# Finer-grained pipelining of the conditioning stage by 128-row chunk, bias loading through the PE, and regrouped residual loads and stores

A Trainium2 kernel in raw Bass, reviewed for correctness before it was run.

## The reference

~~~python
import numpy as np
import jax
import jax.numpy as jnp
def _softmax(x, axis=-1):
    return jax.nn.softmax(x, axis=axis)
def _gelu(x):
    return jax.nn.gelu(x, approximate=True)
def _silu(x):
    return jax.nn.silu(x)
def _sigmoid(x):
    return jax.nn.sigmoid(x)
def _layernorm(x, axis=-1, eps=1e-05):
    m = jnp.mean(x, axis=axis, keepdims=True)
    v = jnp.var(x, axis=axis, keepdims=True)
    return (x - m) / jnp.sqrt(v + eps)
def _scatter_add(tgt, idx, src, axis=0):
    return tgt.at[idx].add(src)
def _segment_sum(src, seg, n):
    return jax.ops.segment_sum(src, seg, n)
kernel_name = 'mk_adaln_ffn_d1_seqx_r8_f71a4a'
def setup_inputs(seed: int=0):
    np.random.seed(seed)
    _w = jnp.asarray
    def _rec_inputs():
        import jax
        import jax.numpy as jnp
        _rk = jax.random.key(seed)
        x = -8.015e-05 + 0.9999 * jax.random.normal(jax.random.fold_in(_rk, 1), (128, 32, 256), jnp.float32)
        _lenS = 32 - jax.random.randint(jax.random.fold_in(_rk, 7), (128,), 0, max(1, 32 // 4) + 1, jnp.int32)
        _lenS2 = 32 - jax.random.randint(jax.random.fold_in(_rk, 8), (128,), 0, max(1, 32 // 4) + 1, jnp.int32)
        cond_1024 = 0.00191187 + 0.999416 * jax.random.normal(jax.random.fold_in(_rk, 11), (128, 128), jnp.float32)
        return (x, cond_1024)
    x, cond_1024 = _rec_inputs()
    def _L0_cond_setup():
        import jax, jax.numpy as jnp
        import numpy as np
        B, N, V_DIM, Q_DIM = (32, 100, 256, 128)
        key = jax.random.key(seed)
        k1, k2, k3, k4 = jax.random.split(key, 4)
        v = jax.random.normal(k1, (B, N, V_DIM), dtype=jnp.float32)
        q = jax.random.normal(k2, (B, Q_DIM), dtype=jnp.float32)
        W3 = jax.random.normal(k3, (Q_DIM, V_DIM), dtype=jnp.float32) * (1.0 / np.sqrt(Q_DIM))
        b3 = jnp.zeros((V_DIM,), dtype=jnp.float32)
        W2 = jax.random.normal(k4, (V_DIM, V_DIM), dtype=jnp.float32) * (1.0 / np.sqrt(V_DIM))
        b2 = jnp.zeros((V_DIM,), dtype=jnp.float32)
        return {'v': v, 'q': q, 'W3': W3, 'b3': b3, 'W2': W2, 'b2': b2}
    _L0_cond_all = _L0_cond_setup()
    _L0_cond_in = {k: v for k, v in _L0_cond_all.items() if k in ('W3', 'b3', 'W2', 'b2')}
    del _L0_cond_all
    def _L0_ffn_setup():
        import jax, jax.numpy as jnp
        import numpy as np
        D_MODEL = 256
        HIDDEN = int(2 * D_MODEL * 4 / 3)
        def ternary_quant(w):
            s = jnp.mean(jnp.abs(w))
            q = jnp.clip(jnp.round(w / s), -1.0, 1.0) * s
            return w + jax.lax.stop_gradient(q - w)
        key = jax.random.key(seed)
        k0, k1, k2, k3 = jax.random.split(key, 4)
        x = jax.random.normal(k0, (4, 512, D_MODEL), dtype=jnp.float32)
        std_in = 1.0 / np.sqrt(D_MODEL)
        std_h = 1.0 / np.sqrt(HIDDEN)
        w1 = jax.random.uniform(k1, (HIDDEN, D_MODEL), jnp.float32, -std_in, std_in)
        w3 = jax.random.uniform(k2, (HIDDEN, D_MODEL), jnp.float32, -std_in, std_in)
        w2 = jax.random.uniform(k3, (D_MODEL, HIDDEN), jnp.float32, -std_h, std_h)
        return {'x': x, 'w1': w1, 'w3': w3, 'w2': w2}
    _L0_ffn_all = _L0_ffn_setup()
    _L0_ffn_in = {k: v for k, v in _L0_ffn_all.items() if k in ('w1', 'w3', 'w2')}
    del _L0_ffn_all
    return {'x': x, 'cond_1024': cond_1024, 'L0_cond_W3': _L0_cond_in['W3'], 'L0_cond_b3': _L0_cond_in['b3'], 'L0_cond_W2': _L0_cond_in['W2'], 'L0_cond_b2': _L0_cond_in['b2'], 'L0_ffn_w1': _L0_ffn_in['w1'], 'L0_ffn_w3': _L0_ffn_in['w3'], 'L0_ffn_w2': _L0_ffn_in['w2']}
def reference(x, cond_1024, L0_cond_W3, L0_cond_b3, L0_cond_W2, L0_cond_b2, L0_ffn_w1, L0_ffn_w3, L0_ffn_w2):
    import jax
    import jax.numpy as jnp
    def _L0_cond_ref(v, q, W3, b3, W2, b2):
        import jax, jax.numpy as jnp
        import numpy as np
        B, N, V_DIM, Q_DIM = (32, 100, 256, 128)
        q_emb = jax.nn.relu(q @ W3 + b3)
        n = v.shape[1]
        v_sum = jnp.sum(v, axis=1, keepdims=True)
        x = (n * v + v_sum) * q_emb[:, None, :]
        return jax.nn.relu(x @ W2 + b2)
    def _L0_ffn_ref(x, w1, w3, w2):
        import jax, jax.numpy as jnp
        import numpy as np
        D_MODEL = 256
        HIDDEN = int(2 * D_MODEL * 4 / 3)
        def ternary_quant(w):
            s = jnp.mean(jnp.abs(w))
            q = jnp.clip(jnp.round(w / s), -1.0, 1.0) * s
            return w + jax.lax.stop_gradient(q - w)
        w1q = ternary_quant(w1)
        w3q = ternary_quant(w3)
        w2q = ternary_quant(w2)
        h1 = jnp.einsum('bsd,hd->bsh', x, w1q)
        h3 = jnp.einsum('bsd,hd->bsh', x, w3q)
        g = jax.nn.silu(h1) * h3
        return jnp.einsum('bsh,dh->bsd', g, w2q)
    x = x + _L0_ffn_ref(_L0_cond_ref(x, cond_1024, L0_cond_W3, L0_cond_b3, L0_cond_W2, L0_cond_b2), L0_ffn_w1, L0_ffn_w3, L0_ffn_w2)
    return x
_drawn_inputs = setup_inputs
def setup_inputs(seed=0):
    import zlib
    import numpy as np
    out = dict(_drawn_inputs(seed))
    spreads = {'L0_cond_b3': (0.0, 0.1), 'L0_cond_b2': (0.0, 0.8)}
    factors = {}
    for name, (base, spread) in spreads.items():
        noise = np.random.default_rng([zlib.crc32(name.encode()), seed]).standard_normal(out[name].shape)
        drawn = base * np.exp(spread * noise) if base else spread * noise
        out[name] = jnp.asarray(drawn.astype(out[name].dtype))
    for name, factor in factors.items():
        out[name] = (out[name] * factor).astype(out[name].dtype)
    return out
~~~

## The kernel before

This version passed the check below.

~~~python
from contextlib import ExitStack
import concourse.bass as bass
from concourse import mybir
F32 = mybir.dt.float32
F32R = mybir.dt.float32r
BF16 = mybir.dt.bfloat16
ALU = mybir.AluOpType
ACT = mybir.ActivationFunctionType
AX = mybir.AxisListType
P = 128
BANK = 512
def adaln_ternary_ffn_kernel(nc, x, cond, W3, b3, W2, b2, w1, w3, w2, out):
    B, S, D = x.shape
    Q = cond.shape[1]
    H = w1.shape[0]
    DC = D // P
    HC = H // P
    HR = H - HC * P
    HR2 = 64
    RM = HR2 + HR
    STEPS = HC + 1
    GT = BANK
    NG = B * S // GT
    GB = GT // S
    TT = GT // P
    W_COUNT = float(H * D)
    assert B == P and Q == P and HR <= 32 + 10 and 2 * HR <= P and NG == 8 and GT % S == 0
    x_v = x.rearrange("b s d -> (b s) d").rearrange("(g t p) d -> g p t d", t=TT, p=P)
    out_v = out.rearrange("b s d -> (b s) d").rearrange("(g t p) d -> g p t d", t=TT, p=P)
    with ExitStack() as ctx:
        def sb(name, shape, dt):
            return ctx.enter_context(nc.sbuf_tensor(name, shape, dt))
        def sem(name):
            return ctx.enter_context(nc.semaphore(name))
        cond_sb = sb("cond_sb", [P, Q], F32)
        condT = sb("condT", [P, B], F32)
        W3_sb = sb("W3_sb", [P, D], F32)
        W2_sb = sb("W2_sb", [P, DC, D], F32)
        b3_sb = sb("b3_sb", [P, DC], F32)
        b2_sb = sb("b2_sb", [P, DC], F32)
        qT = sb("qT", [P, NG, DC, GB], F32)
        w1_sb = sb("w1_sb", [P, STEPS, D], F32)
        w3_sb = sb("w3_sb", [P, STEPS, D], F32)
        w2_sb = sb("w2_sb", [P, DC, H], F32)
        w1_t = sb("w1_t", [P, STEPS, D], BF16)
        w3_t = sb("w3_t", [P, STEPS, D], BF16)
        w2_t = sb("w2_t", [P, DC, H], BF16)
        below = sb("below", [P, STEPS * D], BF16)
        abs_sums = sb("abs_sums", [P, 6], F32)
        scales = sb("scales", [P, 3], F32)
        limits = sb("limits", [P, 3], F32)
        neg_limits = sb("neg_limits", [P, 3], F32)
        inverse = sb("inverse", [P, 3], F32)
        checked = sb("checked", [P, 3], F32)
        out_scale = sb("out_scale", [P, 1], F32)
        T13 = sb("T13", [P, DC, 2 * HC * P + P], F32R)
        T2 = sb("T2", [P, STEPS, D], F32R)
        ident = sb("ident", [P, P], F32)
        ident16 = sb("ident16", [P, P], BF16)
        ones = sb("ones", [P, P], F32)
        xs = [sb(f"xs{u}", [P, TT, D], F32) for u in range(2)]
        vsum = [sb(f"vsum{u}", [P, DC, GB], F32) for u in range(2)]
        y = [sb(f"y{u}", [P, DC, GT], F32) for u in range(2)]
        x1 = [sb(f"x1{u}", [P, DC, GT], F32) for u in range(2)]
        ct = [sb(f"ct{u}", [P, DC, GT], F32) for u in range(2)]
        c_hi = sb("c_hi", [P, NG, DC, GT], F32R)
        c_lo = sb("c_lo", [P, NG, DC, GT], F32R)
        silu = [y[u][:, 0, :] for u in range(2)]
        gf = [y[0][:, 1, :], y[1][:, 1, :], x1[0][:, 0, :]]
        g_hi = [sb(f"g_hi{j}", [P, GT], F32R) for j in range(HC)]
        g_lo = [sb(f"g_lo{j}", [P, GT], F32R) for j in range(HC)]
        g_rest = sb("g_rest", [P, GT], F32R)
        xo = sb("xo", [P, NG, TT, D], F32)
        bank = ctx.enter_context(nc.psum_tensor("bank", [P, 8, BANK], F32))
        xT = [bank[:, 2 * u:2 * u + DC, :] for u in range(2)]
        z = [bank[:, 4 + c, :] for c in range(DC)]
        h1 = [bank[:, 2 * s, :] for s in range(3)]
        h3 = [bank[:, 2 * s + 1, :] for s in range(3)]
        o = [bank[:, 6 + b, :].rearrange("p (t d) -> p t d", t=2) for b in range(TT // 2)]
        condT_ps = bank[:, 4, 0:B]
        qT_ps = bank[:, 5, 0:DC * B].rearrange("p (c b) -> p c b", c=DC)
        sums_ps = bank[:, 6, 0:6]
        w_ps = [bank[:, 6 + b, :].bitcast(BF16) for b in range(2)]
        got_cond, got_W3, got_W2, got_b = sem("got_cond"), sem("got_W3"), sem("got_W2"), sem("got_b")
        got_w1, got_w3, got_w2 = sem("got_w1"), sem("got_w3"), sem("got_w2")
        got_xs = [sem(f"got_xs{u}") for u in range(2)]
        got_xo = sem("got_xo")
        stored = sem("stored")
        const_ready = sem("const_ready")
        zero_ready = sem("zero_ready")
        condT_done, condT_copied, q_done, q_ready = (sem("condT_done"), sem("condT_copied"), sem("q_done"),
                                                     sem("q_ready"))
        abs_done, sums_done, scale_step = sem("abs_done"), sem("sums_done"), sem("scale_step")
        below_done, ternary_done = sem("below_done"), sem("ternary_done")
        wT_done, wT_copied = sem("wT_done"), sem("wT_copied")
        xT_done = sem("xT_done")
        vsum_done = sem("vsum_done")
        y_done = sem("y_done")
        x1_done = sem("x1_done")
        z_done = sem("z_done")
        ct_done = sem("ct_done")
        c_hi_done = sem("c_hi_done")
        ct_free = sem("ct_free")
        h1_done, h3_done = sem("h1_done"), sem("h3_done")
        silu_done, g_done, g_hi_done, g_lo_done = sem("silu_done"), sem("g_done"), sem("g_hi_done"), sem("g_lo_done")
        o_done = [sem(f"o_done{b}") for b in range(2)]
        o_read = [sem(f"o_read{b}") for b in range(2)]
        block = ctx.enter_context(nc.Block())
        def group_batches(ap):
            return ap.rearrange("p c (b s) -> p (c b) s", s=S)
        def over_sequence(ap):
            return ap.unsqueeze(2).broadcast_to([P, DC * GB, S])
        def at(g):
            return g if isinstance(g, int) else bass.ds(g, 1)
        def group_of(tensor, g):
            return tensor[:, g] if isinstance(g, int) else \
                tensor[:, bass.ds(g, 1)].rearrange("p a c n -> p (a c) n")
        def rows_of(j):
            return slice(0, P) if j < HC else slice(0, HR)
        def later(g, j, by):
            return (g, j + by) if j + by < STEPS else (g + 1, j + by - STEPS)
        def h3_of(j):
            return h3[j % 3]
        @block.sync
        def _(sp):
            sp.sem_inc(ct_free, 2)
            sp.dma_start(cond_sb[:], cond).then_inc(got_cond, 16)
            sp.dma_start(W3_sb[:], W3).then_inc(got_W3, 16)
            sp.dma_start(xs[0][:], x_v[0]).then_inc(got_xs[0], 16)
            sp.dma_start(W2_sb[:], W2.rearrange("(c p) n -> p c n", p=P)).then_inc(got_W2, 16)
            sp.dma_start(xs[1][:], x_v[1]).then_inc(got_xs[1], 16)
            for w_sb, w, got in ((w1_sb, w1, got_w1), (w3_sb, w3, got_w3)):
                sp.dma_start(w_sb[:, 0:HC, :], w[0:HC * P, :].rearrange("(j p) d -> p j d", p=P)).then_inc(got, 16)
                sp.dma_start(w_sb[0:HR, HC, :], w[HC * P:H, :]).then_inc(got, 16)
            sp.dma_start(w2_sb[:], w2.rearrange("(c p) h -> p c h", p=P)).then_inc(got_w2, 16)
            with sp.Fori(0, NG // 2 - 1) as i:
                for u in range(2):
                    sp.wait_ge(xT_done, i * 2 + u + 1)
                    sp.dma_start(xs[u][:], x_v[bass.ds(i * 2 + u + 2, 1)].rearrange("a p t d -> p (a t) d")
                                 ).then_inc(got_xs[u], 16)
            for g in range(NG):
                sp.dma_start(xo[:, g], x_v[g]).then_inc(got_xo, 16)
            with sp.Fori(0, NG) as g:
                sp.wait_ge(o_read[0], g + 1)
                sp.wait_ge(o_read[1], g + 1)
                sp.dma_start(out_v[bass.ds(g, 1)].rearrange("a p t d -> p (a t) d"),
                             xo[:, bass.ds(g, 1)].rearrange("p a t d -> p (a t) d")).then_inc(stored, 16)
            sp.wait_ge(stored, 16 * NG)
        @block.gpsimd
        def _(pool):
            for c in range(DC):
                pool.dma_start(b3_sb[:, c:c + 1], b3[c * P:(c + 1) * P].rearrange("(p a) -> p a", a=1)).then_inc(got_b, 16)
                pool.dma_start(b2_sb[:, c:c + 1], b2[c * P:(c + 1) * P].rearrange("(p a) -> p a", a=1)).then_inc(got_b, 16)
            nc.gpsimd.memset(ident[:], 0.0).then_inc(const_ready, 1)
            pool.wait_ge(const_ready, 1)
            nc.gpsimd.affine_select(out=ident[:], in_=ident[:], compare_op=ALU.not_equal, fill=1.0, base=0,
                                    pattern=[[-1, P]], channel_multiplier=1).then_inc(const_ready, 1)
            pool.wait_ge(const_ready, 2)
            nc.gpsimd.tensor_copy(ident16[:], ident[:]).then_inc(const_ready, 1)
            nc.gpsimd.memset(ones[:], 1.0).then_inc(const_ready, 1)
            nc.gpsimd.memset(abs_sums[:], 0.0).then_inc(zero_ready, 1)
            nc.gpsimd.memset(T13[:, :, 2 * HC * P:].bitcast(F32), 0.0).then_inc(zero_ready, 1)
            nc.gpsimd.memset(T2[:, HC, :].bitcast(F32), 0.0).then_inc(zero_ready, 1)
            nc.gpsimd.memset(g_rest[:].bitcast(F32), 0.0).then_inc(zero_ready, 1)
            def scale_by_q(g, u):
                pool.wait_ge(y_done, g + 1)
                qg = group_of(qT, g)
                nc.gpsimd.tensor_tensor(group_batches(x1[u][:]), group_batches(y[u][:]),
                                        over_sequence(qg.rearrange("p c b -> p (c b)")), ALU.mult).then_inc(x1_done, 1)
            pool.wait_ge(q_ready, DC)
            with pool.Fori(0, NG // 2) as i:
                for u in range(2):
                    scale_by_q(i * 2 + u, u)
        @block.scalar
        def _(act):
            act.wait_ge(condT_done, 1)
            nc.scalar.copy(condT[:], condT_ps).then_inc(condT_copied, 1)
            act.wait_ge(got_b, 16 * 4)
            act.wait_ge(q_done, DC)
            for c in range(DC):
                nc.scalar.activation(qT[:, :, c, :], qT_ps[:, c, :].rearrange("p (g b) -> p g b", b=GB), ACT.Relu,
                                     bias=b3_sb[:, c:c + 1]).then_inc(q_ready, 1)
            act.wait_ge(zero_ready, 1)
            n = 0
            for k, (w_sb, got) in enumerate(((w1_sb, got_w1), (w3_sb, got_w3))):
                act.wait_ge(got, 32)
                for part, col in ((w_sb[:, 0:HC, :], 2 * k), (w_sb[0:HR, HC:STEPS, :], 2 * k + 1)):
                    rows = part.shape[0]
                    if n:
                        act.wait_ge(abs_done, n)
                    nc.scalar.activation(below[0:rows, 0:part.shape[1] * D].rearrange("p (j d) -> p j d", d=D), part,
                                         ACT.Abs, accum_out=abs_sums[0:rows, col:col + 1]).then_inc(abs_done, 1)
                    n += 1
            act.wait_ge(got_w2, 16)
            act.wait_ge(abs_done, n)
            nc.scalar.activation(below[:, 0:DC * H], w2_sb[:].rearrange("p c h -> p (c h)"), ACT.Abs,
                                 accum_out=abs_sums[:, 4:5]).then_inc(abs_done, 1)
            def relu_and_hi(g, u):
                act.wait_ge(ct_free, g + 1)
                for c in range(DC):
                    act.wait_ge(z_done, g * DC + c + 1)
                    nc.scalar.activation(ct[u][:, c, :], z[c], ACT.Relu, bias=b2_sb[:, c:c + 1]).then_inc(ct_done, 1)
                act.wait_ge(ct_done, g * DC + DC)
                nc.scalar.copy(group_of(c_hi, g), ct[u][:]).then_inc(c_hi_done, 1)
            with act.Fori(0, NG // 4) as i:
                for u in range(2):
                    relu_and_hi(i * 2 + u, u)
            for g in range(NG // 2, NG - 2):
                relu_and_hi(g, g % 2)
            act.wait_ge(zero_ready, 4)
            for k in range(2):
                act.wait_ge(wT_done, k + 1)
                for c in range(DC):
                    nc.scalar.copy(T13[:, c, k * HC * P:(k + 1) * HC * P], w_ps[c][:, 0:HC * P])
                    nc.scalar.copy(T13[:, c, 2 * HC * P + k * HR2:2 * HC * P + k * HR2 + HR],
                                   w_ps[c][:, HC * P:H]).then_inc(wT_copied, 1)
            for g in range(NG - 2, NG):
                relu_and_hi(g, g % 2)
            act.wait_ge(wT_done, 3)
            half = STEPS // 2
            nc.scalar.copy(T2[:, 0:half, :], w_ps[0][:, 0:half * D].rearrange("p (j d) -> p j d", d=D)
                           ).then_inc(wT_copied, 1)
            nc.scalar.copy(T2[:, half:HC, :], w_ps[1][:, 0:(HC - half) * D].rearrange("p (j d) -> p j d", d=D)
                           ).then_inc(wT_copied, 1)
            for row in (0, HR2):
                nc.scalar.copy(T2[row:row + HR, HC, :], w_ps[1][0:HR, (HC - half) * D:STEPS * D - half * D]
                               ).then_inc(wT_copied, 1)
            def silu_step(g, j):
                r = rows_of(j)
                act.wait_ge(h1_done, g * STEPS + j + 1)
                nc.scalar.activation(silu[j % 2][r], h1[j % 3][r], ACT.Silu, scale=checked[r, 0:1]
                                     ).then_inc(silu_done, 1)
            def hi_step(g, j):
                act.wait_ge(g_done, g * STEPS + j + 1)
                nc.scalar.copy(g_hi[j][:] if j < HC else g_rest[0:HR, :], gf[j % 3][rows_of(j)]).then_inc(g_hi_done, 1)
            act.wait_ge(scale_step, 5)
            silu_step(0, 0)
            with act.Fori(0, NG - 1) as g:
                for j in range(STEPS):
                    silu_step(*later(g, j, 1))
                    hi_step(g, j)
            for j in range(STEPS):
                if j + 1 < STEPS:
                    silu_step(NG - 1, j + 1)
                hi_step(NG - 1, j)
        @block.tensor
        def _(pe):
            pe.wait_ge(got_cond, 16)
            pe.wait_ge(const_ready, 4)
            pe.transpose(condT_ps, cond_sb[:], ident[:]).then_inc(condT_done, 1)
            pe.wait_ge(got_W3, 16)
            pe.wait_ge(condT_copied, 1)
            for c in range(DC):
                pe.matmul(qT_ps[:, c, :], W3_sb[:, c * P:(c + 1) * P], condT[:], start=True, stop=True
                          ).then_inc(q_done, 1)
            def transpose_x(u, load):
                pe.wait_ge(got_xs[u], load * 16 + 16)
                for c in range(DC):
                    for t in range(TT):
                        last = pe.transpose(xT[u][:, c, t * P:(t + 1) * P], xs[u][:, t, c * P:(c + 1) * P], ident[:])
                last.then_inc(xT_done, 1)
            def project_c(g, u):
                pe.wait_ge(x1_done, g + 1)
                pe.wait_ge(ct_done, g * DC)
                for c in range(DC):
                    for k in range(DC):
                        last = pe.matmul(z[c], W2_sb[:, k, c * P:(c + 1) * P], x1[u][:, k, :],
                                         start=(k == 0), stop=(k == DC - 1))
                    last.then_inc(z_done, 1)
            transpose_x(0, 0)
            transpose_x(1, 0)
            pe.wait_ge(abs_done, 5)
            pe.matmul(sums_ps[:, 0:5], ones[:], abs_sums[:, 0:5], start=True, stop=True).then_inc(sums_done, 1)
            pe.wait_ge(got_W2, 16)
            pe.wait_ge(q_ready, DC)
            with pe.Fori(0, NG // 4) as i:
                for u in range(2):
                    project_c(i * 2 + u, u)
                    pe.wait_ge(y_done, i * 2 + u + 1)
                    transpose_x(u, i + 1)
            for g in range(NG // 2, NG - 2):
                project_c(g, g % 2)
                pe.wait_ge(y_done, g + 1)
                transpose_x(g % 2, g // 2 + 1)
            def transpose_w(k, w_t):
                pe.wait_ge(ternary_done, k + 1)
                for c in range(DC):
                    pe.wait_ge(scale_step, 1) if k == 0 else pe.wait_ge(wT_copied, c + 1)
                    for j in range(STEPS):
                        rows = P if j < HC else HR
                        last = pe.transpose(w_ps[c][:, j * P:j * P + rows], w_t[0:rows, j, c * P:(c + 1) * P],
                                            ident16[0:rows, 0:rows])
                last.then_inc(wT_done, 1)
            transpose_w(0, w1_t)
            transpose_w(1, w3_t)
            project_c(NG - 2, 0)
            project_c(NG - 1, 1)
            pe.wait_ge(ternary_done, 3)
            pe.wait_ge(wT_copied, 2 * DC)
            half = STEPS // 2
            for j in range(STEPS):
                rows = P if j < HC else HR
                for c in range(DC):
                    last = pe.transpose(w_ps[j // half][0:rows, (j % half) * D + c * P:(j % half) * D + (c + 1) * P],
                                        w2_t[:, c, j * P:j * P + rows], ident16[:])
            last.then_inc(wT_done, 1)
            def hidden_step(g, j):
                w = P if j < HC else RM
                products = [(h1, j * P, h1_done), (h3, (HC + j) * P, h3_done)] if j < HC else \
                    [(h1, 2 * HC * P, h1_done)]
                passes = [(k, part) for k in range(DC) for part in (c_hi, c_lo)]
                for dst, col, done in products:
                    for i, (k, part) in enumerate(passes):
                        moving = part[:, at(g), k, :]
                        last = pe.matmul(dst[j % 3][0:w, :], T13[:, k, col:col + w], moving,
                                         start=(i == 0), stop=(i == len(passes) - 1))
                    last.then_inc(done, 1)
            def output_step(g, j):
                pe.wait_ge(g_lo_done, g * STEPS + j + 1)
                parts = [(g_hi[j], P), (g_lo[j], P)] if j < HC else [(g_rest, RM)]
                for b in range(TT // 2):
                    if j == 0:
                        pe.wait_ge(o_read[b], g)
                    for i, (part, rows) in enumerate(parts):
                        for t in range(2):
                            col = (2 * b + t) * P
                            last = pe.matmul(o[b][:, t, :], part[0:rows, col:col + P], T2[0:rows, j, :],
                                             start=(j == 0 and i == 0 and t == 0), stop=(j == HC),
                                             skip_group_check=True)
                    if j == HC:
                        last.then_inc(o_done[b], 1)
            pe.wait_ge(y_done, NG)
            pe.wait_ge(ct_done, NG * DC)
            pe.wait_ge(wT_copied, 2 * DC + 4)
            pe.wait_ge(ct_free, 2 + 1)
            hidden_step(0, 0)
            hidden_step(0, 1)
            with pe.Fori(0, NG - 1) as g:
                for j in range(STEPS):
                    if j == STEPS - 2:
                        pe.wait_ge(ct_free, g + 2 + 2)
                    pe.wait_ge(g_done, g * STEPS + j)
                    hidden_step(*later(g, j, 2))
                    output_step(g, j)
            for j in range(STEPS):
                if j + 2 < STEPS:
                    pe.wait_ge(g_done, (NG - 1) * STEPS + j)
                    hidden_step(NG - 1, j + 2)
                output_step(NG - 1, j)
        @block.vector
        def _(dve):
            def sum_and_add(g, u):
                dve.wait_ge(xT_done, g + 1)
                nc.vector.tensor_reduce(vsum[u][:].rearrange("p c b -> p (c b)"), group_batches(xT[u]), AX.X, ALU.add
                                        ).then_inc(vsum_done, 1)
                dve.wait_ge(vsum_done, g + 1)
                nc.vector.scalar_tensor_tensor(
                    out=group_batches(y[u][:]), in0=group_batches(xT[u]), scalar=float(S),
                    in1=over_sequence(vsum[u][:].rearrange("p c b -> p (c b)")), op0=ALU.mult, op1=ALU.add
                ).then_inc(y_done, 1)
            def lo_of_c(g, u):
                dve.wait_ge(c_hi_done, g + 1)
                nc.vector.tensor_tensor(group_of(c_lo, g), ct[u][:], group_of(c_hi, g).bitcast(F32), ALU.subtract
                                        ).then_inc(ct_free, 1)
            def ternary(k, w_sb, w_t, n, col):
                w, t = (a[:].rearrange("p a b -> p (a b)") for a in (w_sb, w_t))
                rows = [(0, P, 0, HC * D), (0, HR, HC * D, STEPS * D)] if k < 2 else [(0, P, 0, DC * H)]
                for r0, r1, a, b in rows:
                    nc.vector.tensor_scalar(below[r0:r1, a:b], w[r0:r1, a:b], neg_limits[r0:r1, col:col + 1], None,
                                            ALU.is_lt).then_inc(below_done, 1)
                dve.wait_ge(below_done, n)
                for i, (r0, r1, a, b) in enumerate(rows):
                    last = nc.vector.scalar_tensor_tensor(
                        out=t[r0:r1, a:b], in0=w[r0:r1, a:b], scalar=limits[r0:r1, col:col + 1],
                        in1=below[r0:r1, a:b], op0=ALU.is_gt, op1=ALU.subtract)
                last.then_inc(ternary_done, 1)
            sum_and_add(0, 0)
            sum_and_add(1, 1)
            dve.wait_ge(sums_done, 1)
            nc.vector.tensor_copy(abs_sums[:, 0:5], sums_ps[:, 0:5]).then_inc(scale_step, 1)
            dve.wait_ge(scale_step, 1)
            nc.vector.tensor_scalar(scales[:, 0:1], abs_sums[:, 0:1], abs_sums[:, 1:2], 1.0 / W_COUNT, ALU.add, ALU.mult)
            nc.vector.tensor_scalar(scales[:, 1:2], abs_sums[:, 2:3], abs_sums[:, 3:4], 1.0 / W_COUNT, ALU.add, ALU.mult)
            nc.vector.tensor_scalar(scales[:, 2:3], abs_sums[:, 4:5], 1.0 / W_COUNT, None, ALU.mult
                                    ).then_inc(scale_step, 1)
            dve.wait_ge(scale_step, 2)
            nc.vector.tensor_scalar(limits[:], scales[:], 0.5, None, ALU.mult)
            nc.vector.tensor_scalar(neg_limits[:], scales[:], -0.5, None, ALU.mult).then_inc(scale_step, 1)
            dve.wait_ge(scale_step, 3)
            nc.vector.reciprocal(inverse[:], scales[:]).then_inc(scale_step, 1)
            dve.wait_ge(scale_step, 4)
            nc.vector.scalar_tensor_tensor(out=checked[:], in0=inverse[:], scalar=0.0, in1=scales[:],
                                           op0=ALU.mult, op1=ALU.add).then_inc(scale_step, 1)
            dve.wait_ge(scale_step, 5)
            nc.vector.tensor_tensor(out_scale[:], checked[:, 1:2], checked[:, 2:3], ALU.mult).then_inc(scale_step, 1)
            with dve.Fori(0, NG // 4) as i:
                for u in range(2):
                    sum_and_add(i * 2 + u + 2, u)
                    lo_of_c(i * 2 + u, u)
            ternary(0, w1_sb, w1_t, 2, 0)
            sum_and_add(NG - 2, 0)
            ternary(1, w3_sb, w3_t, 4, 1)
            sum_and_add(NG - 1, 1)
            lo_of_c(NG - 4, 0)
            lo_of_c(NG - 3, 1)
            ternary(2, w2_sb, w2_t, 5, 2)
            lo_of_c(NG - 2, 0)
            lo_of_c(NG - 1, 1)
            def g_step(g, j):
                n, r = g * STEPS + j, rows_of(j)
                dve.wait_ge(silu_done, n + 1)
                if not (isinstance(g, int) and n < 3):
                    dve.wait_ge(g_lo_done, n - 2)
                if j < HC:
                    dve.wait_ge(h3_done, g * HC + j + 1)
                nc.vector.tensor_tensor(gf[j % 3][r], silu[j % 2][r], h3_of(j)[r] if j < HC else h1[j % 3][HR2:RM, :], ALU.mult
                                        ).then_inc(g_done, 1)
            def lo_step(g, j):
                dve.wait_ge(g_hi_done, g * STEPS + j + 1)
                hi = g_hi[j][:] if j < HC else g_rest[0:HR, :]
                lo = g_lo[j][:] if j < HC else g_rest[HR2:RM, :]
                nc.vector.tensor_tensor(lo, gf[j % 3][rows_of(j)], hi.bitcast(F32), ALU.subtract).then_inc(g_lo_done, 1)
            def residual(g):
                dve.wait_ge(got_xo, 16 * NG)
                for b in range(TT // 2):
                    dve.wait_ge(o_done[b], g + 1)
                    xg = xo[:, at(g), 2 * b:2 * b + 2, :]
                    xg = xg if isinstance(g, int) else xg.rearrange("p a t d -> p (a t) d")
                    nc.vector.scalar_tensor_tensor(out=xg, in0=o[b], scalar=out_scale[:, 0:1], in1=xg,
                                                   op0=ALU.mult, op1=ALU.add).then_inc(o_read[b], 1)
            g_step(0, 0)
            g_step(0, 1)
            lo_step(0, 0)
            with dve.Fori(0, NG - 1) as g:
                for j in range(STEPS):
                    g_step(*later(g, j, 2))
                    lo_step(*later(g, j, 1))
                residual(g)
            for j in range(STEPS):
                if j + 2 < STEPS:
                    g_step(NG - 1, j + 2)
                if j + 1 < STEPS:
                    lo_step(NG - 1, j + 1)
            residual(NG - 1)
_INS = ["x", "cond_1024", "L0_cond_W3", "L0_cond_b3", "L0_cond_W2", "L0_cond_b2", "L0_ffn_w1", "L0_ffn_w3", "L0_ffn_w2"]
_OUTS = [((128, 32, 256), "float32")]
def kernel(**inputs):
    import numpy as _np
    import concourse.bacc as _bacc
    from concourse import mybir as _mybir
    from concourse.bass_utils import run_bass_kernel_spmd as _run
    nc = _bacc.Bacc("TRN2", target_bir_lowering=False, num_devices=1)
    arrays, args = {}, []
    for name in _INS:
        a = _np.ascontiguousarray(inputs[name])
        arrays[f"in_{name}_dram"] = a
        args.append(nc.dram_tensor(f"in_{name}_dram", a.shape, _mybir.dt.from_np(a.dtype), kind="ExternalInput").ap())
    for i, (shape, dtype) in enumerate(_OUTS):
        dt = _mybir.dt.from_np(_np.dtype(dtype))
        args.append(nc.dram_tensor(f"out_{i}_dram", shape, dt, kind="ExternalOutput").ap())
    adaln_ternary_ffn_kernel(nc, *args)
    r = _run(nc, [arrays], core_ids=[0])
    return r.results[0]["out_0_dram"]
~~~

## The change

The change shortens the critical path of the conditioning stage and the kernel's start and tail. The sum, scale and projection steps now signal per 128-row chunk `c`, so Vector, GpSimd, ScalarE and TensorE can overlap within a group. TensorE places the next x transposes between the two halves of `project_c`, and the scale computation moves behind the first loop. Biases arrive as rows and are transposed beside `cond`, the Silu table is touched early, `xo` loads in one DMA, and each half of an output group is stored as soon as its residual is done.

~~~diff
--- before.py
+++ after.py
@@ -32,13 +32,15 @@
             return ctx.enter_context(nc.sbuf_tensor(name, shape, dt))
         def sem(name):
             return ctx.enter_context(nc.semaphore(name))
         cond_sb = sb("cond_sb", [P, Q], F32)
-        condT = sb("condT", [P, B], F32)
+        b_rows = sb("b_rows", [2 * DC, P], F32)
+        condT_b = sb("condT_b", [P, B + 2 * DC], F32)
+        condT = condT_b[:, 0:B]
+        b3_col = [condT_b[:, B + c:B + c + 1] for c in range(DC)]
+        b2_col = [condT_b[:, B + DC + c:B + DC + c + 1] for c in range(DC)]
         W3_sb = sb("W3_sb", [P, D], F32)
         W2_sb = sb("W2_sb", [P, DC, D], F32)
-        b3_sb = sb("b3_sb", [P, DC], F32)
-        b2_sb = sb("b2_sb", [P, DC], F32)
         qT = sb("qT", [P, NG, DC, GB], F32)
         w1_sb = sb("w1_sb", [P, STEPS, D], F32)
         w3_sb = sb("w3_sb", [P, STEPS, D], F32)
         w2_sb = sb("w2_sb", [P, DC, H], F32)
@@ -76,9 +78,9 @@
         z = [bank[:, 4 + c, :] for c in range(DC)]
         h1 = [bank[:, 2 * s, :] for s in range(3)]
         h3 = [bank[:, 2 * s + 1, :] for s in range(3)]
         o = [bank[:, 6 + b, :].rearrange("p (t d) -> p t d", t=2) for b in range(TT // 2)]
-        condT_ps = bank[:, 4, 0:B]
+        condT_b_ps = bank[:, 4, 0:B + 2 * DC]
         qT_ps = bank[:, 5, 0:DC * B].rearrange("p (c b) -> p c b", c=DC)
         sums_ps = bank[:, 6, 0:6]
         w_ps = [bank[:, 6 + b, :].bitcast(BF16) for b in range(2)]
         got_cond, got_W3, got_W2, got_b = sem("got_cond"), sem("got_W3"), sem("got_W2"), sem("got_b")
@@ -97,20 +99,20 @@
         vsum_done = sem("vsum_done")
         y_done = sem("y_done")
         x1_done = sem("x1_done")
         z_done = sem("z_done")
-        ct_done = sem("ct_done")
+        z_read = [sem(f"z_read{c}") for c in range(DC)]
         c_hi_done = sem("c_hi_done")
         ct_free = sem("ct_free")
         h1_done, h3_done = sem("h1_done"), sem("h3_done")
         silu_done, g_done, g_hi_done, g_lo_done = sem("silu_done"), sem("g_done"), sem("g_hi_done"), sem("g_lo_done")
         o_done = [sem(f"o_done{b}") for b in range(2)]
         o_read = [sem(f"o_read{b}") for b in range(2)]
         block = ctx.enter_context(nc.Block())
-        def group_batches(ap):
-            return ap.rearrange("p c (b s) -> p (c b) s", s=S)
+        def by_batch(ap):
+            return ap.rearrange("p (b s) -> p b s", s=S)
         def over_sequence(ap):
-            return ap.unsqueeze(2).broadcast_to([P, DC * GB, S])
+            return ap.unsqueeze(2).broadcast_to([P, GB, S])
         def at(g):
             return g if isinstance(g, int) else bass.ds(g, 1)
         def group_of(tensor, g):
             return tensor[:, g] if isinstance(g, int) else \
@@ -134,24 +136,21 @@
                 sp.dma_start(w_sb[0:HR, HC, :], w[HC * P:H, :]).then_inc(got, 16)
             sp.dma_start(w2_sb[:], w2.rearrange("(c p) h -> p c h", p=P)).then_inc(got_w2, 16)
             with sp.Fori(0, NG // 2 - 1) as i:
                 for u in range(2):
-                    sp.wait_ge(xT_done, i * 2 + u + 1)
+                    sp.wait_ge(xT_done, (i * 2 + u + 1) * DC)
                     sp.dma_start(xs[u][:], x_v[bass.ds(i * 2 + u + 2, 1)].rearrange("a p t d -> p (a t) d")
                                  ).then_inc(got_xs[u], 16)
-            for g in range(NG):
-                sp.dma_start(xo[:, g], x_v[g]).then_inc(got_xo, 16)
+            sp.dma_start(xo[:], x_v.rearrange("g p t d -> p g t d")).then_inc(got_xo, 16)
             with sp.Fori(0, NG) as g:
-                sp.wait_ge(o_read[0], g + 1)
-                sp.wait_ge(o_read[1], g + 1)
-                sp.dma_start(out_v[bass.ds(g, 1)].rearrange("a p t d -> p (a t) d"),
-                             xo[:, bass.ds(g, 1)].rearrange("p a t d -> p (a t) d")).then_inc(stored, 16)
-            sp.wait_ge(stored, 16 * NG)
+                for b in range(TT // 2):
+                    sp.wait_ge(o_read[b], g + 1)
+                    sp.dma_start(out_v[bass.ds(g, 1), :, 2 * b:2 * b + 2].rearrange("a p t d -> p (a t) d"),
+                                 xo[:, bass.ds(g, 1), 2 * b:2 * b + 2].rearrange("p a t d -> p (a t) d")
+                                 ).then_inc(stored, 16)
+            sp.wait_ge(stored, 16 * NG * (TT // 2))
         @block.gpsimd
         def _(pool):
-            for c in range(DC):
-                pool.dma_start(b3_sb[:, c:c + 1], b3[c * P:(c + 1) * P].rearrange("(p a) -> p a", a=1)).then_inc(got_b, 16)
-                pool.dma_start(b2_sb[:, c:c + 1], b2[c * P:(c + 1) * P].rearrange("(p a) -> p a", a=1)).then_inc(got_b, 16)
             nc.gpsimd.memset(ident[:], 0.0).then_inc(const_ready, 1)
             pool.wait_ge(const_ready, 1)
             nc.gpsimd.affine_select(out=ident[:], in_=ident[:], compare_op=ALU.not_equal, fill=1.0, base=0,
                                     pattern=[[-1, P]], channel_multiplier=1).then_inc(const_ready, 1)
@@ -162,25 +161,28 @@
             nc.gpsimd.memset(T13[:, :, 2 * HC * P:].bitcast(F32), 0.0).then_inc(zero_ready, 1)
             nc.gpsimd.memset(T2[:, HC, :].bitcast(F32), 0.0).then_inc(zero_ready, 1)
             nc.gpsimd.memset(g_rest[:].bitcast(F32), 0.0).then_inc(zero_ready, 1)
             def scale_by_q(g, u):
-                pool.wait_ge(y_done, g + 1)
-                qg = group_of(qT, g)
-                nc.gpsimd.tensor_tensor(group_batches(x1[u][:]), group_batches(y[u][:]),
-                                        over_sequence(qg.rearrange("p c b -> p (c b)")), ALU.mult).then_inc(x1_done, 1)
+                for c in range(DC):
+                    pool.wait_ge(y_done, g * DC + c + 1)
+                    nc.gpsimd.tensor_tensor(by_batch(x1[u][:, c, :]), by_batch(y[u][:, c, :]),
+                                            over_sequence(group_of(qT, g)[:, c, :]), ALU.mult).then_inc(x1_done, 1)
             pool.wait_ge(q_ready, DC)
             with pool.Fori(0, NG // 2) as i:
                 for u in range(2):
                     scale_by_q(i * 2 + u, u)
         @block.scalar
         def _(act):
+            act.dma_start(b_rows[0:DC, :], b3.rearrange("(c p) -> c p", p=P)).then_inc(got_b, 16)
+            act.dma_start(b_rows[DC:2 * DC, :], b2.rearrange("(c p) -> c p", p=P)).then_inc(got_b, 16)
+            act.wait_ge(const_ready, 2)
+            nc.scalar.activation(below[:, 0:1], ident[:, 0:1], ACT.Silu)
             act.wait_ge(condT_done, 1)
-            nc.scalar.copy(condT[:], condT_ps).then_inc(condT_copied, 1)
-            act.wait_ge(got_b, 16 * 4)
+            nc.scalar.copy(condT_b[:], condT_b_ps).then_inc(condT_copied, 1)
             act.wait_ge(q_done, DC)
             for c in range(DC):
                 nc.scalar.activation(qT[:, :, c, :], qT_ps[:, c, :].rearrange("p (g b) -> p g b", b=GB), ACT.Relu,
-                                     bias=b3_sb[:, c:c + 1]).then_inc(q_ready, 1)
+                                     bias=b3_col[c]).then_inc(q_ready, 1)
             act.wait_ge(zero_ready, 1)
             n = 0
             for k, (w_sb, got) in enumerate(((w1_sb, got_w1), (w3_sb, got_w3))):
                 act.wait_ge(got, 32)
@@ -198,10 +200,10 @@
             def relu_and_hi(g, u):
                 act.wait_ge(ct_free, g + 1)
                 for c in range(DC):
                     act.wait_ge(z_done, g * DC + c + 1)
-                    nc.scalar.activation(ct[u][:, c, :], z[c], ACT.Relu, bias=b2_sb[:, c:c + 1]).then_inc(ct_done, 1)
-                act.wait_ge(ct_done, g * DC + DC)
+                    nc.scalar.activation(ct[u][:, c, :], z[c], ACT.Relu, bias=b2_col[c]).then_inc(z_read[c], 1)
+                act.wait_ge(z_read[DC - 1], g + 1)
                 nc.scalar.copy(group_of(c_hi, g), ct[u][:]).then_inc(c_hi_done, 1)
             with act.Fori(0, NG // 4) as i:
                 for u in range(2):
                     relu_and_hi(i * 2 + u, u)
@@ -246,43 +248,47 @@
         @block.tensor
         def _(pe):
             pe.wait_ge(got_cond, 16)
             pe.wait_ge(const_ready, 4)
-            pe.transpose(condT_ps, cond_sb[:], ident[:]).then_inc(condT_done, 1)
+            pe.transpose(condT_b_ps[:, 0:B], cond_sb[:], ident[:])
+            pe.wait_ge(got_b, 16 * 2)
+            pe.transpose(condT_b_ps[:, B:B + 2 * DC], b_rows[:], ident[0:2 * DC, 0:2 * DC]).then_inc(condT_done, 1)
             pe.wait_ge(got_W3, 16)
             pe.wait_ge(condT_copied, 1)
             for c in range(DC):
-                pe.matmul(qT_ps[:, c, :], W3_sb[:, c * P:(c + 1) * P], condT[:], start=True, stop=True
+                pe.matmul(qT_ps[:, c, :], W3_sb[:, c * P:(c + 1) * P], condT, start=True, stop=True
                           ).then_inc(q_done, 1)
             def transpose_x(u, load):
                 pe.wait_ge(got_xs[u], load * 16 + 16)
                 for c in range(DC):
                     for t in range(TT):
                         last = pe.transpose(xT[u][:, c, t * P:(t + 1) * P], xs[u][:, t, c * P:(c + 1) * P], ident[:])
-                last.then_inc(xT_done, 1)
-            def project_c(g, u):
-                pe.wait_ge(x1_done, g + 1)
-                pe.wait_ge(ct_done, g * DC)
-                for c in range(DC):
-                    for k in range(DC):
-                        last = pe.matmul(z[c], W2_sb[:, k, c * P:(c + 1) * P], x1[u][:, k, :],
-                                         start=(k == 0), stop=(k == DC - 1))
-                    last.then_inc(z_done, 1)
+                    last.then_inc(xT_done, 1)
+            def project_c(g, u, c):
+                pe.wait_ge(z_read[c], g)
+                for k in range(DC):
+                    if c == 0:
+                        pe.wait_ge(x1_done, g * DC + k + 1)
+                    last = pe.matmul(z[c], W2_sb[:, k, c * P:(c + 1) * P], x1[u][:, k, :],
+                                     start=(k == 0), stop=(k == DC - 1))
+                last.then_inc(z_done, 1)
             transpose_x(0, 0)
             transpose_x(1, 0)
-            pe.wait_ge(abs_done, 5)
-            pe.matmul(sums_ps[:, 0:5], ones[:], abs_sums[:, 0:5], start=True, stop=True).then_inc(sums_done, 1)
             pe.wait_ge(got_W2, 16)
             pe.wait_ge(q_ready, DC)
             with pe.Fori(0, NG // 4) as i:
                 for u in range(2):
-                    project_c(i * 2 + u, u)
-                    pe.wait_ge(y_done, i * 2 + u + 1)
+                    project_c(i * 2 + u, u, 0)
+                    pe.wait_ge(y_done, (i * 2 + u + 1) * DC)
                     transpose_x(u, i + 1)
+                    project_c(i * 2 + u, u, 1)
+            pe.wait_ge(abs_done, 5)
+            pe.matmul(sums_ps[:, 0:5], ones[:], abs_sums[:, 0:5], start=True, stop=True).then_inc(sums_done, 1)
             for g in range(NG // 2, NG - 2):
-                project_c(g, g % 2)
-                pe.wait_ge(y_done, g + 1)
+                project_c(g, g % 2, 0)
+                pe.wait_ge(y_done, (g + 1) * DC)
                 transpose_x(g % 2, g // 2 + 1)
+                project_c(g, g % 2, 1)
             def transpose_w(k, w_t):
                 pe.wait_ge(ternary_done, k + 1)
                 for c in range(DC):
                     pe.wait_ge(scale_step, 1) if k == 0 else pe.wait_ge(wT_copied, c + 1)
@@ -291,11 +297,13 @@
                         last = pe.transpose(w_ps[c][:, j * P:j * P + rows], w_t[0:rows, j, c * P:(c + 1) * P],
                                             ident16[0:rows, 0:rows])
                 last.then_inc(wT_done, 1)
             transpose_w(0, w1_t)
+            project_c(NG - 2, 0, 0)
+            project_c(NG - 2, 0, 1)
             transpose_w(1, w3_t)
-            project_c(NG - 2, 0)
-            project_c(NG - 1, 1)
+            project_c(NG - 1, 1, 0)
+            project_c(NG - 1, 1, 1)
             pe.wait_ge(ternary_done, 3)
             pe.wait_ge(wT_copied, 2 * DC)
             half = STEPS // 2
             for j in range(STEPS):
@@ -328,14 +336,15 @@
                                              start=(j == 0 and i == 0 and t == 0), stop=(j == HC),
                                              skip_group_check=True)
                     if j == HC:
                         last.then_inc(o_done[b], 1)
-            pe.wait_ge(y_done, NG)
-            pe.wait_ge(ct_done, NG * DC)
-            pe.wait_ge(wT_copied, 2 * DC + 4)
             pe.wait_ge(ct_free, 2 + 1)
+            pe.wait_ge(y_done, NG * DC)
             hidden_step(0, 0)
             hidden_step(0, 1)
+            for c in range(DC):
+                pe.wait_ge(z_read[c], NG)
+            pe.wait_ge(wT_copied, 2 * DC + 4)
             with pe.Fori(0, NG - 1) as g:
                 for j in range(STEPS):
                     if j == STEPS - 2:
                         pe.wait_ge(ct_free, g + 2 + 2)
@@ -349,16 +358,17 @@
                 output_step(NG - 1, j)
         @block.vector
         def _(dve):
             def sum_and_add(g, u):
-                dve.wait_ge(xT_done, g + 1)
-                nc.vector.tensor_reduce(vsum[u][:].rearrange("p c b -> p (c b)"), group_batches(xT[u]), AX.X, ALU.add
-                                        ).then_inc(vsum_done, 1)
-                dve.wait_ge(vsum_done, g + 1)
-                nc.vector.scalar_tensor_tensor(
-                    out=group_batches(y[u][:]), in0=group_batches(xT[u]), scalar=float(S),
-                    in1=over_sequence(vsum[u][:].rearrange("p c b -> p (c b)")), op0=ALU.mult, op1=ALU.add
-                ).then_inc(y_done, 1)
+                for c in range(DC):
+                    dve.wait_ge(xT_done, g * DC + c + 1)
+                    nc.vector.tensor_reduce(vsum[u][:, c, :], by_batch(xT[u][:, c, :]), AX.X, ALU.add
+                                            ).then_inc(vsum_done, 1)
+                for c in range(DC):
+                    dve.wait_ge(vsum_done, g * DC + c + 1)
+                    nc.vector.scalar_tensor_tensor(
+                        out=by_batch(y[u][:, c, :]), in0=by_batch(xT[u][:, c, :]), scalar=float(S),
+                        in1=over_sequence(vsum[u][:, c, :]), op0=ALU.mult, op1=ALU.add).then_inc(y_done, 1)
             def lo_of_c(g, u):
                 dve.wait_ge(c_hi_done, g + 1)
                 nc.vector.tensor_tensor(group_of(c_lo, g), ct[u][:], group_of(c_hi, g).bitcast(F32), ALU.subtract
                                         ).then_inc(ct_free, 1)
@@ -375,8 +385,12 @@
                         in1=below[r0:r1, a:b], op0=ALU.is_gt, op1=ALU.subtract)
                 last.then_inc(ternary_done, 1)
             sum_and_add(0, 0)
             sum_and_add(1, 1)
+            with dve.Fori(0, NG // 4) as i:
+                for u in range(2):
+                    sum_and_add(i * 2 + u + 2, u)
+                    lo_of_c(i * 2 + u, u)
             dve.wait_ge(sums_done, 1)
             nc.vector.tensor_copy(abs_sums[:, 0:5], sums_ps[:, 0:5]).then_inc(scale_step, 1)
             dve.wait_ge(scale_step, 1)
             nc.vector.tensor_scalar(scales[:, 0:1], abs_sums[:, 0:1], abs_sums[:, 1:2], 1.0 / W_COUNT, ALU.add, ALU.mult)
@@ -392,12 +406,8 @@
             nc.vector.scalar_tensor_tensor(out=checked[:], in0=inverse[:], scalar=0.0, in1=scales[:],
                                            op0=ALU.mult, op1=ALU.add).then_inc(scale_step, 1)
             dve.wait_ge(scale_step, 5)
             nc.vector.tensor_tensor(out_scale[:], checked[:, 1:2], checked[:, 2:3], ALU.mult).then_inc(scale_step, 1)
-            with dve.Fori(0, NG // 4) as i:
-                for u in range(2):
-                    sum_and_add(i * 2 + u + 2, u)
-                    lo_of_c(i * 2 + u, u)
             ternary(0, w1_sb, w1_t, 2, 0)
             sum_and_add(NG - 2, 0)
             ternary(1, w3_sb, w3_t, 4, 1)
             sum_and_add(NG - 1, 1)
@@ -419,30 +429,32 @@
                 dve.wait_ge(g_hi_done, g * STEPS + j + 1)
                 hi = g_hi[j][:] if j < HC else g_rest[0:HR, :]
                 lo = g_lo[j][:] if j < HC else g_rest[HR2:RM, :]
                 nc.vector.tensor_tensor(lo, gf[j % 3][rows_of(j)], hi.bitcast(F32), ALU.subtract).then_inc(g_lo_done, 1)
-            def residual(g):
-                dve.wait_ge(got_xo, 16 * NG)
-                for b in range(TT // 2):
-                    dve.wait_ge(o_done[b], g + 1)
-                    xg = xo[:, at(g), 2 * b:2 * b + 2, :]
-                    xg = xg if isinstance(g, int) else xg.rearrange("p a t d -> p (a t) d")
-                    nc.vector.scalar_tensor_tensor(out=xg, in0=o[b], scalar=out_scale[:, 0:1], in1=xg,
-                                                   op0=ALU.mult, op1=ALU.add).then_inc(o_read[b], 1)
+            def residual(g, b):
+                dve.wait_ge(o_done[b], g + 1)
+                xg = xo[:, at(g), 2 * b:2 * b + 2, :]
+                xg = xg if isinstance(g, int) else xg.rearrange("p a t d -> p (a t) d")
+                nc.vector.scalar_tensor_tensor(out=xg, in0=o[b], scalar=out_scale[:, 0:1], in1=xg,
+                                               op0=ALU.mult, op1=ALU.add).then_inc(o_read[b], 1)
+            dve.wait_ge(got_xo, 16)
             g_step(0, 0)
             g_step(0, 1)
             lo_step(0, 0)
             with dve.Fori(0, NG - 1) as g:
                 for j in range(STEPS):
                     g_step(*later(g, j, 2))
+                    if j == STEPS - 1:
+                        residual(g, 0)
                     lo_step(*later(g, j, 1))
-                residual(g)
+                residual(g, 1)
             for j in range(STEPS):
                 if j + 2 < STEPS:
                     g_step(NG - 1, j + 2)
                 if j + 1 < STEPS:
                     lo_step(NG - 1, j + 1)
-            residual(NG - 1)
+            for b in range(TT // 2):
+                residual(NG - 1, b)
 _INS = ["x", "cond_1024", "L0_cond_W3", "L0_cond_b3", "L0_cond_W2", "L0_cond_b2", "L0_ffn_w1", "L0_ffn_w3", "L0_ffn_w2"]
 _OUTS = [((128, 32, 256), "float32")]
 def kernel(**inputs):
     import numpy as _np
~~~

## The check

The check is the build for the chip, then a run in the instruction-level simulator with its race detector on. The run must end, and the outputs must be finite and agree with the reference within bounds. The ways it can end:

A. it passes
B. a data race: two accesses to the same memory (SBUF, PSUM or DRAM) that nothing orders, a PSUM bank conflict among them
C. a semaphore race: a wait that different increments can meet, or an increment or clear that is not ordered with a wait and can change what the wait sees
D. deadlock or hang: instructions wait on each other for ever, whether the build finds the cycle, the simulator stops, or the run times out
E. NaN or inf turns up in an output or on the way
F. wrong values: finite, but they differ from the reference by more than the check allows
G. a read of memory that was never written or still holds another tile's data, or an access out of bounds
H. the build refuses the kernel: no space, an operand or instruction that the hardware rules do not allow, or a check of the builder such as low-precision accumulation
I. the chip stops the program with an error

## The review, before the run

Constants: DC=2, NG=8, STEPS=6, HC=5, HR=42, TT=4, GB=16.

**x1, least trusted.** `x1[u]` is shared by groups g and g+2. GpSimd writes it in `scale_by_q` and TensorE reads it in `project_c`. The only GpSimd guard is `pool.wait_ge(y_done, g * DC + c + 1)`; no semaphore says that x1 is free.

The old code got that order indirectly. All four `project_c(g)` matmuls preceded `transpose_x` for g+2 on TensorE. So `xT_done`, then `y_done`, then the GpSimd write came after every read.

The new order is `project_c(i * 2 + u, u, 0)`, `transpose_x(u, i + 1)`, `project_c(i * 2 + u, u, 1)`. The last call reads both `x1[u][:, k, :]` after the transposes have signalled.

Trace g=0:
- Transposing group 2 raises `xT_done` to 5 and 6.
- Vector, in `sum_and_add(2, 0)`, waits only for those and its own `vsum_done`, then raises `y_done` to 5.
- GpSimd passes `y_done >= 5` and writes `x1[0][:, 0, :]` for group 2.
- TensorE's `project_c(0, 0, 1)` may still be reading group 0 there. Its completion shows in `z_done` = 2, then `z_read[1]`, then `c_hi_done`.
- Vector waits for that `c_hi_done` in `lo_of_c(0, 0)`, which comes after `sum_and_add(2, 0)`.

No chain reaches the GpSimd write. The Trainium skill (Trainium Architecture — The Big Picture) says engines synchronise only through semaphores, so the time of three Vector passes is not an ordering. The same holds for g=0..5, including the unrolled g=4 and 5. An x1-free wait on GpSimd, or both projections before the transposes, would close it.

**y and vsum:** safe. `project_c(g, u, 0)` waits `x1_done` up to 2g+2 before the transposes, so GpSimd has read y(g) before Vector writes y(g+2).

**xT banks 0–3:** safe. `pe.wait_ge(y_done, (i * 2 + u + 1) * DC)` covers both chunks. The SP reload of `xs` waits for both `xT_done` increments.

**z banks 4 and 5:** safe. `z_read[c]` rises once per group and TensorE waits for g. First use follows `condT_copied` and `q_ready`. Hidden steps 0 and 1 use banks 0–3; the waits for `z_read` = 8 precede step 2.

**T13 and T2:** the wait for `wT_copied` 8 moved later, but the earlier `pe.wait_ge(wT_copied, 2 * DC)` covers T13. T2 and banks 6/7 are first used by `output_step`, after the 8.

**Biases:** two DMAs give `got_b` = 32. The two transposes fill columns 0–131 before one copy. ACT's bias reads follow its copy through `condT_copied` and `q_done`. `b_rows` [4,128] against `ident[0:4, 0:4]` gives [128,4].

**Silu warm-up into `below`:** safe. It precedes the ACT copy that signals `condT_copied`; that returns through `q_done` before the first Abs.

**Scales:** `sums_done` now follows the loops on both engines. Bank 6 is reused only after `scale_step` 1.

**Deadlock:** `project_c(7)` needs `z_read[0]` = 7, so ACT's `relu_and_hi(6)`, which needs `ct_free` 7 from `lo_of_c(4)`; Vector reaches it after `sum_and_add(7)`. No cycle. `residual(g, 0)` waits for `output_step(g, 5)`, whose `g_lo_done` 6g+6 is already issued.

**Output:** `o_read[b]` rises once per group; `stored` reaches 16·8·2 = 256. `xo` is loaded once and waited for at 16.

**Build:** SBUF grows by about 0.5 KiB to about 203 KiB per partition, under 208. In the four-dimensional `xo` source, g and t merge (stride 131072 = 4·32768).

**Numerics:** the arithmetic and the accumulation order are unchanged.

Chances: A 8%, B 84%, C 2%, D 1%, E 0.5%, F 1.5%, G 0.5%, H 2%, I 0.5%.
Forecast: B.

## The result

The version failed with a data race.

~~~text
RaceCondition: Single-core race (core 0)
WRITE(x10) without proper synchronization with prior op READ(x10) which is PE instruction #31, but this WRITE is only synchronized with PE instructions through #30.
Prior Instruction I-464 :  PE Matmult wait:S[z_read1]>=R[PE_tmp_430] out=[dt.float32@bank_set+2560:[[4096, 128], [1, 512]]] in=[dt.float32@x10_set:[[1024, 128], [1, 512]], dt.float32@W2_sb_set+128:[[512, 128], [1, 128]]] start_tensor_calc=True stop_tensor_calc=False tile_size=(128, 128) tile_position=(0, 0) 
Current Instruction I-156 :  PL TensorTensor out=[dt.float32@x10_set:[[1024, 128], [1, 512]]] in=[dt.float32@y0_set:[[1024, 128], [1, 512]], dt.float32@qT_set:R[Pool_tmp_161][[256, 128], [1, 16], [0, 32]]] op=AluOpType.mult  update:S[x1_done]++1
~~~

## The repair

A later version passed the same check. Against the failing version:

~~~diff
--- before.py
+++ after.py
@@ -167,8 +167,11 @@
                     nc.gpsimd.tensor_tensor(by_batch(x1[u][:, c, :]), by_batch(y[u][:, c, :]),
                                             over_sequence(group_of(qT, g)[:, c, :]), ALU.mult).then_inc(x1_done, 1)
             pool.wait_ge(q_ready, DC)
-            with pool.Fori(0, NG // 2) as i:
+            for g in range(2):
+                scale_by_q(g, g)
+            with pool.Fori(1, NG // 2) as i:
                 for u in range(2):
+                    pool.wait_ge(z_done, (i * 2 + u - 1) * DC)
                     scale_by_q(i * 2 + u, u)
         @block.scalar
         def _(act):
~~~

## Why

**The fault.** `x1[u]` is shared by groups g and g+2. GpSimd writes it in `scale_by_q` behind one wait per chunk, `pool.wait_ge(y_done, g * DC + c + 1)`. TensorE reads it in `project_c`. Nothing told GpSimd that the reads were finished.

In the earlier kernel all four matmuls of `project_c` came before the `transpose_x` that feeds group g+2. The chain `xT_done`, then `y_done`, then the GpSimd write therefore followed every read. The change put the transposes between the two halves:

- `project_c(i * 2 + u, u, 0)`
- `transpose_x(u, i + 1)`
- `project_c(i * 2 + u, u, 1)`

The second half reads the same two chunks of `x1[u]`, but comes after the instructions that release the next write.

**Counting to the message.** Number the TensorE matmuls and transposes from 1.

- The `cond` and bias transposes are 1 and 2.
- The two `qT_ps` matmuls are 3 and 4.
- `transpose_x(0, 0)` is 5 to 12 and `transpose_x(1, 0)` is 13 to 20.
- In trip i=0, u=0, `project_c` with c=0 is 21 and 22.
- The transposes of group 2 are 23 to 30.
- `project_c` with c=1 begins at 31.

The operands agree. The output at `bank_set+2560` is 5 · 512, which is `z[1]`. `W2_sb_set+128` is k=0, c=1, and `x10_set` with no offset is chunk 0 of `x1[0]`. The wait on `z_read1` is the one in `project_c`.

The write into `x10_set` is GpSimd's chunk 0 of group 2, which waits for `y_done` 5. Vector raises that only after both of its reductions, so after `xT_done` 6. The transpose that raises `xT_done` to 6 is instruction 30. That is why the write is "only synchronized with PE instructions through #30", while the read is #31.

No other path reaches GpSimd in time. The completion of `project_c(0, 0, 1)` shows in `z_done`, `z_read[1]` and `c_hi_done`. Vector waits for that `c_hi_done` in `lo_of_c(0, 0)`, which follows `sum_and_add(2, 0)` in its code.

**The repair.** The line that cures it is `pool.wait_ge(z_done, (i * 2 + u - 1) * DC)`. For group g it waits for (g−1) · 2. Each group raises `z_done` twice, once per c, so that value is reached when the c=1 half of group g−2 ends. For group 2 it is 2, signalled by the k=1 matmul right after #31. Matmuls complete in order, so #31 is finished too. The same wait covers `x1[1]`. This is a real ordering edge on the reader's completion, so it cures the fault and does not just silence the checker.

The other lines serve that wait. `for g in range(2)` takes out groups 0 and 1, for which no earlier reader exists and the threshold would be −2 and 0. `pool.Fori(1, NG // 2)` then starts at group 2. No line of the repair is unrelated.

The wait adds no cycle: nothing that `project_c(g-2, u, 1)` or the TensorE instructions ahead of it wait for depends on `x1` of group g.

**Not settled.** The message shows one pair. That groups 3 to 7 had the same gap follows from the code; the message does not show it. Putting both projections back before the transposes should also close the gap; not run.

## On a chip

It could do harm: the engines run independently and only semaphores order them (skill page "Trainium Architecture — The Big Picture"), so GpSimd could overwrite `x1[u]` while TensorE still reads it, giving a wrong second chunk of `z` with no error. By the code, the second Vector reduction (the first waits only for the c=0 transposes), one further Vector pass and the GpSimd write's own start lie between the last transpose and the overwrite, so it would probably need TensorE to be delayed. No chip run is shown.

## The review in hindsight

The review named the fault and chose its letter. The deciding step was to ask of `x1[u]` what frees it, not what fills it: "no semaphore says that x1 is free". It then recovered the order that the old code supplied only by the placement of the matmuls before `transpose_x`, and saw that the new placement of `project_c(i * 2 + u, u, 1)` took it away.

The trace of g=0, with `xT_done` at 5 and 6 and `y_done` at 5, is the chain that the tool reports as ending at PE instruction 30. The review also followed the other possible path, through `z_done`, `z_read[1]` and `c_hi_done`, and showed that Vector waits for it too late. It refused to count the Vector passes as an ordering. Its first suggested cure, an x1-free wait on GpSimd, is what the repair adds through `z_done`.

## What to carry to other kernels

When a reader is split into parts and other work is placed between them, list every buffer that the later part still reads, and look for what allows its next overwrite. An order that came only from program position on one engine, passed on through a chain of other semaphores, is lost when the reading instruction moves past the one that signals. Give a reused buffer a wait on its last reader's completion, with the count worked out per group, and start the loop after the groups that have no earlier reader.
